# A change to a kernel

A Trainium2 kernel in raw Bass. Each change is traced through the code before it is run; then its result is given, and at the end why.

## The inputs

The reference program's inputs, by name, type and shape:

~~~text
x: float32 [6250, 64]
src: int32 [206250]
dst: int32 [206250]
edge_attr_4: float32 [206250, 4]
L0_gnn_WM: float32 [4, 128, 64]
L0_gnn_bM: float32 [4, 64]
L0_gnn_WU: float32 [4, 1216, 64]
L0_gnn_bU: float32 [4, 64]
L0_gnn_gamma_t: float32 [4, 64]
L0_gnn_beta_t: float32 [4, 64]
L0_gnn_Wmix: float32 [4, 64, 64]
L0_gnn_bmix: float32 [4, 64]
L0_gnn_gamma_o: float32 [4, 64]
L0_gnn_beta_o: float32 [4, 64]
~~~

## The kernel

This version passes the check below. Parts that the changes do not touch are left out, as marked.

~~~python
import math
from contextlib import ExitStack
import concourse.bass as bass
from concourse import mybir
F32, I32, BF16 = mybir.dt.float32, mybir.dt.int32, mybir.dt.bfloat16
ALU = mybir.AluOpType
ACT = mybir.ActivationFunctionType
AX = mybir.AxisListType
ds = bass.ds
P = 128
N = 6250
E = 206250
D = 64
LAYERS = 4
AGGS = 6
DELTA = 2.5
EPS = 1e-5
TILES = -(-N // P)
TT = TILES + 1
HALF = TT // 2
DUMMY = TILES
LAST = N - (TILES - 1) * P
FC = HALF * P
VALID = ((HALF - 1) * P + LAST, (HALF - 1) * P)
BLOCK = 550
BLOCKS = E // BLOCK
SEARCHES = TILES + 1
ROUND = 64
WIN_STEP, WIN = 16, ROUND + 16
WINDOWS = E // WIN_STEP + 1
WIN_DIRECT = (E - WIN) // WIN_STEP + 1
TAIL0 = WIN_DIRECT * WIN_STEP
TAIL_REAL = E - TAIL0
TAIL = (WINDOWS - WIN_DIRECT - 1) * WIN_STEP + WIN
GROUP, SLOTS = 7, 3
BODY = GROUP * SLOTS
ITERS = -(-(ROUND + -(-E // P)) // BODY)
COLS = ITERS * BODY
FLATC = COLS + ROUND
COUNTING = max(ROUND + 2, ITERS)
BIG_TILES = -(-(E // (ROUND + 1)) // P)
BIG_GROUP = 4
BINS = ROUND + 2
BT = BINS * TILES
SCAN_CHUNKS = 7
SCAN = BT // SCAN_CHUNKS
PAY = D + 4
HUGE = 3.0e38
WIDE = 4 * P
FULL = VALID[1] // WIDE
A_AB, A_U, A_U0, A_MIX, A_BM, A_COL = 0, 128, 704, 768, 832, 896
A_ALL = A_COL + 6
NU = 3 * AGGS // 2
W_AB, W_U0, W_MIX, W_BM, W_COL, W_U = 0, 256, 384, 512, 576, 582
W_ALL = W_U + (2 * NU + 1) * D
C_BMIX, C_GT, C_BT, C_GO, C_BO, C_BU = (W_COL + i for i in range(6))
PAIRS = [(5, 0), (1, 2), (4, 3)]
def build(nc, x, src, dst, WM, bM, WU, bU, gamma_t, beta_t, Wmix, bmix, gamma_o, beta_o, out):
    assert E == BLOCKS * BLOCK and BLOCKS <= 512
    assert BT == SCAN * SCAN_CHUNKS and SCAN <= 512 and VALID[1] == FULL * WIDE
    windows = nc.dram_tensor("windows", (WINDOWS, WIN), I32).ap()
    pos_d = nc.dram_tensor("pos_d", (TILES * P, PAY), F32).ap()
    table = nc.dram_tensor("table", (TILES * P, 2 * D), F32).ap()
    with ExitStack() as ctx:
        def sb(name, shape, dt=F32):
            return ctx.enter_context(nc.sbuf_tensor(name, shape, dt))
        def sem(name):
            return ctx.enter_context(nc.semaphore(name))
# ... lines 69 to 73 left out
        tiny = sb("tiny", [P, 1])
        epsc = sb("epsc", [P, 1])
        weights = sb("weights", [P, LAYERS + 1, A_ALL])
        W = sb("W", [P, W_ALL])
        flat = sb("flat", [P, 3, FLATC], I32)
        colo = sb("colo", [1, TT], I32)
        nid = sb("nid", [P, TILES], I32)
        rank_i = sb("rank_i", [P, TILES], I32)
        scal = sb("scal", [P, 8, TT])
        DEG, RDEN, HAS, AMP, ATT, TMP0, TMP1, LEN = (scal[:, k, :] for k in range(8))
        XP = sb("XP", [P, TILES, PAY])
        acc = sb("acc", [P, 2, TT, 2 * D])
        SS, MM = acc[:, 0, :, :], acc[:, 1, :, :]
        MS = sb("MS", [P, TT, 2 * D])
        B = sb("B", [P, TT, D])
        hT = sb("hT", [P, FC])
        HU = sb("HU", [P, TT, D])
        HUT = sb("HUT", [P, FC])
# ... lines 92 to 94 left out
        SM = sb("SM", [P, 2 * D])
        QM = sb("QM", [P, 2 * D])
        XB = sb("XB", [P, 3 * D])
        MMH = sb("MMH", [P, 2 * D])
        VS = sb("VS", [P, 2 * D])
        negid = sb("negid", [P, P])
        ident = D3[:, 0:P]
        WS = sb("WS", [P, P])
        sums_u = sb("sums_u", [P, HALF])
        sums_o = sb("sums_o", [P, FULL + 1])
        col = sb("col", [P, 16])
        Z = MS[:, :, :].rearrange("p t f -> p (t f)")[:, 0:FC]
        OT = MS[:, :, :].rearrange("p t f -> p (t f)")[:, FC:2 * FC]
        AGT = MS[:, 0:9, :].rearrange("p (c s) n -> p c (s n)", c=3)
        JUNK = HU[:, :, :].rearrange("p t f -> p (t f)")
        bank = [ctx.enter_context(nc.psum_tensor(f"bank{i}", [P, 512], F32)) for i in range(8)]
# ... lines 111 to 116 left out
        LT = sb("LT", [64, 1])
        LT2 = sb("LT2", [P, 1])
        used = [0]
        def small(n, dt=F32, rows=P):
            used[0] += n
            assert used[0] <= FC
            v = HUT[0:rows, used[0] - n:used[0]]
            return v if dt == F32 else v.bitcast(dt)
        nd = small(SEARCHES)
        ndi = small(SEARCHES, I32)
        c1 = small(SEARCHES)
        c2 = small(SEARCHES)
        blki = small(SEARCHES, I32)
        rp = small(SEARCHES)
        key = small(TILES)
        binsi = small(COUNTING, I32)
        start_i = small(TILES, I32)
        win_i = small(TILES, I32)
        offb = small(4 * TILES, I32).rearrange("p (k t) -> p k t", k=4)
        body_k = small(COUNTING)
        tail_i = small(TAIL, I32, rows=1)
        flatHU = HU[:, :, :].rearrange("p t f -> p (t f)")
# ... lines 139 to 147 left out
        flatMS = MS[:, :, :].rearrange("p t f -> p (t f)")
# ... lines 149 to 152 left out
        shrug = B[:, :, :].rearrange("p t f -> p (t f)")[:, 0:10 * BLOCK // 2].bitcast(BF16).rearrange("p (s b) -> p s b", b=BLOCK)
        onehot = flatMS[:, 4096:4096 + BT // 2].bitcast(BF16)
        before = flatMS[:, 0:BT]
        pack = acc[:, :, :, :].rearrange("p a t f -> p (a t f)")[:, 0:TT * 3 * ROUND].bitcast(I32).rearrange("p (t w) -> p t w", w=3 * ROUND)
        past = HU[:, 0:TILES, :].bitcast(I32)
        pay = XP
        names = ("passed big_reset big_mx big_mx2 big_ready big_found big_rows kb_done big_v big_next big_added ld_x ld_w ld_smp smp_done smp_ps c1_done win_st tail_ld "
                 "pool_c dve_c c2_done hot_done ps1 ps1_used ps2 rank_done pos_ld win_ld lenT lt_done colps colo_done "
                 "packed flat_done turns_done its_c sc_pos xp_act h0_done h0_ps h0_ev v a "
                 "w_now w_rest a_ps b_ps b_done tab_ready tab_sc idx_ready added cls "
                 "tile_in v_ps var_done vs_done turned agt hu_ps hut_done mean_done sq_done var_sum fold_ps "
                 "aff1 ws_done zb_done leaky mix_ps z_done ot_done aff2 r_done h_next root fin_ps fin_ev fin_sc").split()
        S = {n: sem(n) for n in names}
        gat = [sem(f"gathered{i}") for i in range(SLOTS)]
        blk_s = [sem(f"block_found{i}") for i in range(7)]
        def wait(eng, s, value):
            eng.wait_ge(S[s] if isinstance(s, str) else s, value)
            if not isinstance(value, int):
                eng.sem_inc(S["passed"])
        def chained(eng, name):
            n = [0]
            def step(ins):
                n[0] += 1
                ins.then_inc(S[name], 1)
                eng.wait_ge(S[name], n[0])
            return step
# ... lines 179 to 181 left out
        BIG_STEPS = 17
        STEPS_ALL = 8
        h3 = hT[:, :].rearrange("p (j n) -> p j n", n=P)
# ... lines 185 to 189 left out
        steps = [slice(m * WIDE, min((m + 1) * WIDE, FC)) for m in range(FULL + 1)]
        def load_offsets(dve, c0):
            _, values = nc.values_load_multi_w_load_instructions(
                flat[0:1, 2, ds(c0, GROUP)], engines=[mybir.EngineType.DVE], min_val=0, max_val=DUMMY * 2 * D,
                skip_runtime_bounds_check_because="flat holds tile numbers up to DUMMY, times 2 * D")
            return values
        @block.sync
        def _(sp):
            with nc.allow_non_contiguous_dma(reason="one sample of each block"):
                sp.dma_start(samples_i[0:1, :], bass.AP(dst.tensor, 0, [[E, 1], [BLOCK, BLOCKS]])).then_inc(S["ld_smp"], 16)
            sp.wait_ge(S["dve_c"], 1)
            full = N // TILES
            sp.dma_start(pay[0:full, :, 0:D], x[0:full * TILES, :].rearrange("(p i) f -> p i f", i=TILES)).then_inc(S["ld_x"], 16)
            rest = N - full * TILES
            sp.dma_start(pay[full:full + 1, 0:rest, 0:D], x[full * TILES:N, :].rearrange("(p i) f -> p i f", p=1)).then_inc(S["ld_x"], 16)
            even = WIN_DIRECT // 16 * 16
            sp.dma_start(windows[0:even, :], bass.AP(src.tensor, 0, [[WIN_STEP, even], [1, WIN]])).then_inc(S["win_st"], 16)
            sp.dma_start(windows[even:WIN_DIRECT, :],
                         bass.AP(src.tensor, even * WIN_STEP, [[WIN_STEP, WIN_DIRECT - even], [1, WIN]])).then_inc(S["win_st"], 16)
            sp.dma_start(tail_i[0:1, 0:TAIL_REAL], src[TAIL0:E].rearrange("(p f) -> p f", p=1)).then_inc(S["tail_ld"], 16)
            sp.wait_ge(S["tail_ld"], 16)
            for i in range(WINDOWS - WIN_DIRECT):
                sp.dma_start(windows[WIN_DIRECT + i:WIN_DIRECT + i + 1, :],
                             tail_i[0:1, i * WIN_STEP:i * WIN_STEP + WIN]).then_inc(S["win_st"], 16)
            sp.wait_ge(S["sc_pos"], 16 * TILES)
            sp.dma_start(XP[:, :, :], pos_d.rearrange("(t p) f -> p t f", p=P)).then_inc(S["pos_ld"], 16)
            sp.wait_ge(S["fin_sc"], 16 * TILES)
        @block.scalar
        def _(act):
            act.wait_ge(S["dve_c"], 1)
            for h in range(2):
                r = slice(64 * h, 64 * h + 64)
                w = weights[r, 0:LAYERS, :]
                act.dma_start(w[:, :, A_AB:A_AB + 64], WM[:, 0:64, :].rearrange("l k n -> k l n")).then_inc(S["ld_w"], 16)
                act.dma_start(w[:, :, A_AB + 64:A_AB + 128], WM[:, 64:128, :].rearrange("l k n -> k l n")).then_inc(S["ld_w"], 16)
                act.dma_start(w[:, :, A_U0:A_U0 + 64], WU[:, 0:64, :].rearrange("l k n -> k l n")).then_inc(S["ld_w"], 16)
                act.dma_start(w[:, :, A_MIX:A_MIX + 64], Wmix.rearrange("l k n -> k l n")).then_inc(S["ld_w"], 16)
                for c, pair in enumerate(PAIRS):
                    for s in range(3):
                        k0 = 64 + s * AGGS * D + pair[h] * D
                        o = A_U + c * 192 + s * 64
                        act.dma_start(w[:, :, o:o + 64], WU[:, k0:k0 + D, :].rearrange("l k n -> k l n")).then_inc(S["ld_w"], 16)
                with nc.allow_non_contiguous_dma(reason="one value per partition"):
                    for o, v in ((C_BMIX, bmix), (C_GT, gamma_t), (C_BT, beta_t), (C_GO, gamma_o), (C_BO, beta_o), (C_BU, bU)):
                        act.dma_start(w[:, :, A_COL - W_COL + o:A_COL - W_COL + o + 1], v.rearrange("l (k n) -> k l n", n=1)).then_inc(S["ld_w"], 16)
            act.dma_start(weights[:, 0:LAYERS, A_BM:A_BM + D], bass.AP(bM.tensor, 0, [[0, P], [D, LAYERS], [1, D]])).then_inc(S["ld_w"], 16)
            act.wait_ge(S["win_ld"], 1)
            nc.scalar.activation(TMP1, DEG, ACT.Ln, bias=onesf[:, 0:1]).then_inc(S["a"], 1)
            act.wait_ge(S["h0_done"], 1)
            nc.scalar.activation(c1[:, 0:TILES], c2[:, 0:TILES], ACT.Sqrt, bias=epsc[:, :], scale=1.0 / D).then_inc(S["a"], 1)
            for j in range(HALF):
                act.wait_ge(S["h0_ps"], j + 1)
                ins = nc.scalar.copy(hT[:, j * P:(j + 1) * P], bank[2 + j % 2][:, 0:P]).then_inc(S["h0_ev"], 1)
                if j % 4 == 3 or j == HALF - 1:
                    act.wait_ge(S["h0_ev"], j + 1)
                    act.sem_inc(S["h_next"])
            act.wait_ge(S["turns_done"], 1)
            with act.Fori(0, TT) as t:
                o = act.value_load(colo[0:1, ds(t, 1)], min_val=0, max_val=COLS)
                wait(act, "packed", t + 1)
                wait(act, "flat_done", t + 1)
                nc.scalar.copy(flat[:, :, ds(o, ROUND)],
                               pack[:, ds(t, 1), :].rearrange("p t (k j) -> p (t k) j", k=3)).then_inc(S["flat_done"], 1)
            its = act.value_load(turns[0:1, 0:1], min_val=1, max_val=ITERS)
            with act.Fori(0, LAYERS) as l:
                for m in range(FULL + 1):
                    t0, n = 8 * m, min(8, TT - 8 * m)
                    wait(act, "a_ps", l * (FULL + 1) + m + 1)
                    a3 = bank[5 + m % 2][:, 0:n * D].rearrange("p (t f) -> p t f", f=D)
                    nc.scalar.copy(MS[:, t0:t0 + n, 0:D], a3)
                    nc.scalar.activation(MS[:, t0:t0 + n, D:2 * D], a3, ACT.Square).then_inc(S["tab_ready"], 1)
                def tile(t):
                    k = l * TILES + t
                    at = ds(t, 1)
                    flat2 = lambda v: v[:, at, :].rearrange("p t f -> p (t f)")
                    end = act.value_load(colo[0:1, ds(t + 1, 1)], min_val=0, max_val=COLS)
                    wait(act, "added", l * its * BODY + end + 1)
                    s, q, b = sums[:, ds(t * (2 * D), D)], sums[:, ds(t * (2 * D) + D, D)], flat2(B)
                    nc.scalar.mul(QM[:, 0:D], q, RDEN[:, at])
                    nc.scalar.activation(QM[:, D:2 * D], s, ACT.Square, scale=RDEN[:, at])
                    nc.scalar.mul(XB[:, 0:D], b, DEG[:, at])
                    nc.scalar.mul(XB[:, D:2 * D], b, HAS[:, at])
                    nc.scalar.mul(XB[:, 2 * D:3 * D], b, HAS[:, at])
                    nc.scalar.mul(MMH[:, :], flat2(MM), HAS[:, at])
                    nc.scalar.mul(D3[:, P:2 * P], ident, AMP[:, at])
                    nc.scalar.mul(D3[:, 2 * P:3 * P], ident, ATT[:, at])
                    nc.scalar.copy(SM[:, 0:D], s)
                    nc.scalar.mul(SM[:, D:2 * D], s, RDEN[:, at]).then_inc(S["tile_in"], 1)
                    wait(act, "v_ps", k + 1)
                    nc.scalar.activation(VS[:, 0:D], bank[0][:, 0:D], ACT.Relu).then_inc(S["var_done"], 1)
                    wait(act, "var_done", k + 1)
                    nc.scalar.activation(VS[:, D:2 * D], VS[:, 0:D], ACT.Sqrt, bias=tiny[:, :]).then_inc(S["vs_done"], 1)
                    for c in range(3):
                        wait(act, "turned", 3 * k + c + 1)
                        nc.scalar.copy(AGT[:, c, :], bank[1 + c][:, 0:3 * P]).then_inc(S["agt"], 1)
# ... lines 285 to 295 left out
                def norm(n, src, scale2):
                    wait(act, "mean_done", l * 2 + n + 1)
                    nc.scalar.activation(JUNK[:, 0:VALID[1]], src[:, 0:VALID[1]], ACT.Square, bias=c_nmu,
                                         accum_out=c_sq[:, 0:1])
                    nc.scalar.activation(JUNK[0:64, rest], src[0:64, rest], ACT.Square, bias=c_nmu[0:64, :],
                                         accum_out=c_sq[0:64, 1:2]).then_inc(S["sq_done"], 1)
                    wait(act, "var_sum", l * 2 + n + 1)
                    nc.scalar.activation(c_std, c_var, ACT.Sqrt, bias=epsc[:, :], scale=scale2 / N).then_inc(S["root"], 1)
# ... lines 304 to 313 left out
        def _(pool):
# ... lines 315 to 338 left out
            for t in range(TILES):
                nc.gpsimd.indirect_dma_start(pack[:, t, 0:WIN], None, windows,
                                             bass.IndirectOffsetOnAxis(ap=win_i[:, t:t + 1], axis=0)).then_inc(blk_s[t // 7], 16)
            pool.wait_ge(S["turns_done"], 1)
            more = pool.value_load(extra[0:1, 0:1], min_val=0, max_val=E // ROUND)
            its = pool.value_load(turns[0:1, 0:1], min_val=1, max_val=ITERS)
            with pool.Fori(0, LAYERS) as l:
                for t in range(TILES):
                    if t % 8 == 0:
                        wait(pool, "tab_ready", l * (FULL + 1) + t // 8 + 1)
                    nc.gpsimd.indirect_dma_start(table, bass.IndirectOffsetOnAxis(ap=nid[:, t:t + 1], axis=0),
                                                 MS[:, t, :], None).then_inc(S["tab_sc"], 16)
                wait(pool, "tab_sc", l * (16 * TILES) + 16 * TILES)
# ... lines 352 to 364 left out
                            nc.gpsimd.inc_swdge_sem([S["big_found"], S["big_rows"]], [16, 16 * ROUND], mode="sub")
                            pool.sem_inc(S["big_reset"])
                    pool.sem_inc(S["passed"])
# ... lines 368 to 379 left out
        def _(dve):
            step = chained(dve, "v")
            def take_next_table_weights(l):
                now = weights[:, l:l + 1, :] if isinstance(l, int) else weights[:, ds(l, 1), :]
                now = now.rearrange("p l w -> p (l w)")
                for h in range(2):
                    r = slice(64 * h, 64 * h + 64)
                    nc.vector.tensor_copy(W[r, W_AB + 64 * h:W_AB + 64 * h + 64], now[r, A_AB:A_AB + D])
                    nc.vector.tensor_copy(W[r, W_AB + P + 64 * h:W_AB + P + 64 * h + 64], now[r, A_AB + D:A_AB + 2 * D])
                nc.vector.tensor_copy(W[:, W_BM:W_BM + D], now[:, A_BM:A_BM + D]).then_inc(S["w_now"], 1)
            nc.vector.memset(onesf[:, :], 1.0)
            nc.vector.memset(ones_bf[:, :], 1.0)
            nc.vector.memset(tiny[:, :], 1e-30)
            nc.vector.memset(epsc[:, :], EPS)
            nc.vector.memset(tail_i[0:1, :], 0)
            nc.vector.memset(W[:, :], 0.0)
            nc.vector.memset(sums_u[:, :], 0.0)
            nc.vector.memset(sums_o[:, :], 0.0)
            nc.vector.memset(col[:, :], 0.0)
            nc.vector.memset(scal[:, :, :], 0.0)
            nc.vector.memset(flat[:, 0:2, :], 0)
            nc.vector.memset(flat[:, 2, :], DUMMY * 2 * D)
            nc.vector.memset(pack[:, DUMMY, 0:2 * ROUND], 0)
            nc.vector.memset(weights[:, LAYERS, :], 0.0)
            nc.vector.memset(pay[96:128, :, :], 0.0).then_inc(S["dve_c"], 1)
            dve.wait_ge(S["dve_c"], 1)
            nc.vector.nop().then_inc(S["flat_done"], 1)
            nc.vector.nop().then_inc(S["big_added"], 1)
            nc.vector.nop().then_inc(S["added"], 1)
            nc.vector.nop().then_inc(S["hut_done"], 1)
            dve.wait_ge(S["ld_smp"], 16)
            nc.vector.tensor_copy(samples[0:1, :], samples_i[0:1, :]).then_inc(S["smp_done"], 1)
            dve.wait_ge(S["pool_c"], 6)
            nc.vector.tensor_copy(binsf[:, :], binsi[:, :])
            nc.vector.tensor_scalar(below_bf[:, :], junk[:, 0:P], -1.0, None, ALU.mult)
            step(nc.vector.tensor_copy(nd[:, :], ndi[:, :]))
            nc.vector.tensor_scalar(negid[:, :], ident, -1.0, None, ALU.mult)
# ... lines 417 to 420 left out
            dve.wait_ge(S["smp_ps"], 1)
            for i in range(SEARCHES):
                ins = nc.vector.tensor_scalar(shrug[:, i % 10, 0:BLOCKS], bank[7][:, 0:BLOCKS], nd[:, i:i + 1], 0.0,
                                              ALU.is_lt, ALU.add, accum_out=c1[:, i:i + 1])
                if i % 10 == 9:
                    step(ins)
                    r = slice(i - 9, i + 1)
                    step(nc.vector.tensor_scalar(c1[:, r], c1[:, r], -1.0, 0.0, ALU.add, ALU.max))
                    nc.vector.tensor_copy(blki[:, r], c1[:, r]).then_inc(S["c1_done"], 1)
# ... lines 430 to 461 left out
            nc.vector.tensor_copy(rank_i[:, :], c2[:, 0:TILES]).then_inc(S["rank_done"], 1)
            dve.wait_ge(S["pos_ld"], 16)
            XC = XP[:, :, :].rearrange("p t f -> p f t")
            nc.vector.tensor_copy(DEG[:, 0:TILES], XC[:, D + 2, :])
# ... lines 466 to 471 left out
            x3 = XP[:, :, 0:D]
            h0 = B[:, 0:TILES, :]
            b3 = [P, TILES, D]
            mean, dev = c1[:, 0:TILES], c2[:, 0:TILES]
            sq3 = flatMS[:, 0:TILES * D].rearrange("p (t f) -> p t f", f=D)
            nc.vector.memset(B[:, TILES, :], 0.0)
            step(nc.vector.tensor_reduce(mean, x3, AX.X, ALU.add))
            step(nc.vector.tensor_scalar(mean, mean, 1.0 / D, None, ALU.mult))
            step(nc.vector.tensor_tensor(h0, x3, mean.unsqueeze(2).to_broadcast(b3), ALU.subtract))
            step(nc.vector.tensor_tensor(sq3, h0, h0, ALU.mult))
            nc.vector.tensor_reduce(dev, sq3, AX.X, ALU.add).then_inc(S["h0_done"], 1)
            dve.wait_ge(S["ld_w"], 16 * (2 * (4 + NU + 6) + 1))
            take_next_table_weights(0)
            dve.wait_ge(S["lenT"], 1)
            nc.vector.tensor_reduce(LT[0:TILES, :], bank[0][0:TILES, 0:P], AX.X, ALU.max).then_inc(S["lt_done"], 1)
            nc.vector.tensor_reduce(LT2[:, :], DEG, AX.X, ALU.max).then_inc(S["big_mx"], 1)
            dve.wait_ge(S["a"], 2)
            step(nc.vector.reciprocal(rp[:, 0:TILES], mean))
            step(nc.vector.tensor_tensor(h0, h0, rp[:, 0:TILES].unsqueeze(2).to_broadcast(b3), ALU.mult))
            nc.vector.tensor_scalar(B[:, :, :], B[:, :, :], 0.0, None, ALU.max).then_inc(S["h0_done"], 1)
            dve.wait_ge(S["big_mx2"], 1)
            step(nc.vector.tensor_reduce(LT2[0:1, :], bank[0][0:1, P:2 * P], AX.X, ALU.max))
            step(nc.vector.tensor_scalar(extra[0:1, :], LT2[0:1, :], -1.0, 0.0, ALU.add, ALU.max))
# ... lines 495 to 501 left out
            nc.vector.tensor_copy(turns[0:1, :], turns_f[0:1, :]).then_inc(S["turns_done"], 1)
# ... lines 503 to 527 left out
            nc.vector.tensor_copy(idx[:, :], flat[:, 0, 0:BODY]).then_inc(S["idx_ready"], SLOTS)
# ... lines 529 to 535 left out
                        def step(ins):
                            count[0] += 1
                            ins.then_inc(S["big_v"], 1)
                            wait(dve, "big_v", n * BIG_STEPS + count[0])
# ... lines 540 to 565 left out
                            nc.vector.tensor_copy(big_idx, nxt[:, ds(q * BIG_GROUP, BIG_GROUP)]).then_inc(S["big_next"], 1)
# ... lines 567 to 576 left out
                    nc.vector.tensor_scalar(kb[:, :], kb[:, :], float(ROUND), None, ALU.add).then_inc(S["kb_done"], 1)
# ... lines 578 to 581 left out
                def step(ins):
                    n_step[0] += 1
                    ins.then_inc(S["cls"], 1)
                    wait(dve, "cls", l * STEPS_ALL + n_step[0])
# ... lines 586 to 597 left out
                nc.vector.tensor_copy(W[:, W_COL:W_U], now[:, A_COL:A_ALL]).then_inc(S["w_rest"], 1)
# ... lines 599 to 620 left out
                def norm(n, parts, scale2, gam, bet):
                    wait(dve, "fold_ps", l * 5 + 2 * n + 1 + (n > 0))
                    step(nc.vector.tensor_reduce(c_sum, bank[7][:, 0:parts], AX.X, ALU.add))
                    nc.vector.tensor_scalar(c_nmu, c_sum, -1.0 / N, None, ALU.mult).then_inc(S["mean_done"], 1)
                    wait(dve, "fold_ps", l * 5 + 2 * n + 2 + (n > 0))
                    nc.vector.tensor_reduce(c_var, bank[7][:, 0:2], AX.X, ALU.add).then_inc(S["var_sum"], 1)
                    wait(dve, "root", l * 2 + n + 1)
                    step(nc.vector.reciprocal(c_rstd, c_std))
                    step(nc.vector.tensor_scalar(c_scale, c_rstd, W[:, gam:gam + 1], math.sqrt(scale2), ALU.mult, ALU.mult))
                    return nc.vector.scalar_tensor_tensor(c_bias, c_nmu, c_scale, W[:, bet:bet + 1], ALU.mult, ALU.add)
# ... lines 631 to 653 left out
                    nc.vector.tensor_tensor(hT[:, r], OT[:, r], hT[:, r], ALU.add).then_inc(S["h_next"], 1)
# ... lines 655 to 661 left out
        def _(pe):
            pe.wait_ge(S["smp_done"], 1)
            pe.wait_ge(S["dve_c"], 1)
            nc.tensor.matmul(bank[7][:, 0:BLOCKS], onesf[0:1, 0:P], samples[0:1, :], start=True, stop=True).then_inc(S["smp_ps"], 1)
            pe.wait_ge(S["hot_done"], 1)
            for k in range(SCAN_CHUNKS):
                nc.tensor.matmul(bank[k][:, 0:SCAN], ones_bf[:, :], onehot[:, k * SCAN:(k + 1) * SCAN],
                                 start=True, stop=True).then_inc(S["ps1"], 1)
            for k in range(SCAN_CHUNKS):
                pe.wait_ge(S["ps1_used"], k + 1)
                nc.tensor.matmul(bank[k][:, 0:SCAN], below_bf[:, :], onehot[:, k * SCAN:(k + 1) * SCAN],
                                 start=True, stop=True).then_inc(S["ps2"], 1)
            pe.wait_ge(S["win_ld"], 1)
            nc.tensor.transpose(bank[0][0:TILES, 0:P], LEN[:, 0:TILES], ident).then_inc(S["lenT"], 1)
            pe.wait_ge(S["lt_done"], 1)
            nc.tensor.matmul(bank[1][0:1, 0:TT], LT[0:TILES, :], prefix[0:TILES, :], start=True, stop=True).then_inc(S["colps"], 1)
            pe.wait_ge(S["big_mx"], 1)
            nc.tensor.transpose(bank[0][0:1, P:2 * P], LT2[:, :], ident).then_inc(S["big_mx2"], 1)
            pe.wait_ge(S["h0_done"], 2)
            for j in range(HALF):
                if j >= 2:
                    pe.wait_ge(S["h0_ev"], j - 1)
                nc.tensor.transpose(bank[2 + j % 2][:, 0:P], B[:, 2 * j:2 * j + 2, :], ident).then_inc(S["h0_ps"], 1)
            with pe.Fori(0, LAYERS) as l:
                def project(out_bank, w, ready, done):
                    for m, r in enumerate(steps):
                        if ready == "tab_ready":
                            wait(pe, "h_next", l * len(steps) + m + 1)
                        if m >= 2:
                            wait(pe, ready, l * (FULL + 1) + m - 1)
                        for j in range(r.start // P, r.stop // P):
                            o = (j % 4) * P
                            ins = nc.tensor.matmul(bank[out_bank + m % 2][:, o:o + P], h3[:, j, :], W[:, w:w + P], start=True, stop=True)
                        ins.then_inc(S[done], 1)
                wait(pe, "w_now", l + 1)
                project(5, W_AB, "tab_ready", "a_ps")
                project(1, W_AB + P, "b_done", "b_ps")
                wait(pe, "b_done", (l + 1) * (FULL + 1))
                wait(pe, "w_rest", l + 1)
                def tile(t, half, last):
                    k = l * TILES + t
                    wait(pe, "tile_in", k + 1)
                    nc.tensor.matmul(bank[0][:, 0:D], ident, QM[:, 0:D], start=True, stop=False)
                    nc.tensor.matmul(bank[0][:, 0:D], negid[:, :], QM[:, D:2 * D], start=False, stop=True).then_inc(S["v_ps"], 1)
                    nc.tensor.matmul(bank[1][:, 0:3 * P], SM[:, :], D3[:, :], start=True, stop=False)
                    nc.tensor.matmul(bank[1][:, 0:3 * P], XB[:, 0:2 * D], D3[:, :], start=False, stop=True).then_inc(S["turned"], 1)
                    nc.tensor.matmul(bank[2][:, 0:3 * P], MMH[:, :], D3[:, :], start=True, stop=False)
                    nc.tensor.matmul(bank[2][:, 0:3 * P], XB[:, D:3 * D], D3[:, :], start=False, stop=True).then_inc(S["turned"], 1)
                    wait(pe, "vs_done", k + 1)
                    nc.tensor.matmul(bank[3][:, 0:3 * P], VS[:, :], D3[:, :], start=True, stop=True).then_inc(S["turned"], 1)
                    for c in range(3):
                        wait(pe, "agt", 3 * k + c + 1)
                        for i in range(3):
                            w = W_U + (2 * (3 * c + i) + (1 - half)) * D
                            ins = nc.tensor.matmul(bank[4][:, 0:P], W[:, w:w + P], AGT[:, c, i * P:(i + 1) * P],
                                                   start=False, stop=last and c == 2 and i == 2)
                    if last:
                        ins.then_inc(S["hu_ps"], 1)
                def own(j):
                    nc.tensor.matmul(bank[4][:, 0:P], W[:, W_U0:W_U0 + P], hT[:, ds(j * P, P)], start=True, stop=False)
# ... lines 722 to 749 left out
_INS = ["x", "src", "dst", "WM", "bM", "WU", "bU", "gamma_t", "beta_t", "Wmix", "bmix", "gamma_o", "beta_o"]
def kernel(**inputs):
# ... lines 752 to 756 left out
    for name in _INS:
        a = np.ascontiguousarray(inputs[name if name in ("x", "src", "dst") else "L0_gnn_" + name])
        arrays[f"in_{name}"] = a
        args.append(nc.dram_tensor(f"in_{name}", a.shape, mybir.dt.from_np(a.dtype), kind="ExternalInput").ap())
    out = nc.dram_tensor("out_x", (N, D), F32, kind="ExternalOutput").ap()
# ... lines 762 to 765 left out
~~~

## The check

Each version is built for the chip and then run in the instruction-level simulator with its race detector on. The run must end, and the outputs must be finite and agree with the reference within bounds. A version can fail by a data race, a semaphore race, a deadlock, NaN or inf, wrong values, a read of memory that it has not written, or a refusal by the build. The simulator fills memory that was never written with NaN and refuses most reads of bytes that still belong to an earlier tile.

## Change 1, to the kernel above

~~~diff
--- before.py
+++ after.py
@@ -128,6 +128,7 @@
         c2 = small(SEARCHES)
         blki = small(SEARCHES, I32)
         rp = small(SEARCHES)
+        ndh = small(SEARCHES)
         key = small(TILES)
         binsi = small(COUNTING, I32)
         start_i = small(TILES, I32)
@@ -150,16 +151,18 @@
         samples = flatHU[0:1, BLOCKS:2 * BLOCKS]
         found = flatMS[:, 0:7 * BLOCK].rearrange("p (s b) -> p s b", b=BLOCK).bitcast(I32)
         junk = flatMS[:, 7 * BLOCK:7 * BLOCK + P]
-        shrug = B[:, :, :].rearrange("p t f -> p (t f)")[:, 0:10 * BLOCK // 2].bitcast(BF16).rearrange("p (s b) -> p s b", b=BLOCK)
+        flatB = B[:, :, :].rearrange("p t f -> p (t f)")
+        shrug = flatB[:, 0:10 * BLOCK // 2].bitcast(BF16).rearrange("p (s b) -> p s b", b=BLOCK)
+        signs = flatB[:, 5 * BLOCK:5 * BLOCK + BLOCKS].bitcast(BF16).rearrange("p (s b) -> p s b", s=2)
         onehot = flatMS[:, 4096:4096 + BT // 2].bitcast(BF16)
         before = flatMS[:, 0:BT]
         pack = acc[:, :, :, :].rearrange("p a t f -> p (a t f)")[:, 0:TT * 3 * ROUND].bitcast(I32).rearrange("p (t w) -> p t w", w=3 * ROUND)
         past = HU[:, 0:TILES, :].bitcast(I32)
         pay = XP
-        names = ("passed big_reset big_mx big_mx2 big_ready big_found big_rows kb_done big_v big_next big_added ld_x ld_w ld_smp smp_done smp_ps c1_done win_st tail_ld "
+        names = ("passed big_reset big_mx big_mx2 big_ready big_found big_rows kb_done big_v big_next big_added ld_x ld_w ld_smp smp_done smp_ps ndh_done c1_ps c1_done win_st tail_ld "
                  "pool_c dve_c c2_done hot_done ps1 ps1_used ps2 rank_done pos_ld win_ld lenT lt_done colps colo_done "
                  "packed flat_done turns_done its_c sc_pos xp_act h0_done h0_ps h0_ev v a "
-                 "w_now w_rest a_ps b_ps b_done tab_ready tab_sc idx_ready added cls "
+                 "w_now w_rest a_ps b_ps b_done tab_ready tab_first tab_sc idx_ready added cls "
                  "tile_in v_ps var_done vs_done turned agt hu_ps hut_done mean_done sq_done var_sum fold_ps "
                  "aff1 ws_done zb_done leaky mix_ps z_done ot_done aff2 r_done h_next root fin_ps fin_ev fin_sc").split()
         S = {n: sem(n) for n in names}
@@ -202,6 +205,23 @@
             sp.dma_start(pay[0:full, :, 0:D], x[0:full * TILES, :].rearrange("(p i) f -> p i f", i=TILES)).then_inc(S["ld_x"], 16)
             rest = N - full * TILES
             sp.dma_start(pay[full:full + 1, 0:rest, 0:D], x[full * TILES:N, :].rearrange("(p i) f -> p i f", p=1)).then_inc(S["ld_x"], 16)
+            for h in range(2):
+                r = slice(64 * h, 64 * h + 64)
+                w = weights[r, 0:LAYERS, :]
+                sp.dma_start(w[:, :, A_AB:A_AB + 64], WM[:, 0:64, :].rearrange("l k n -> k l n")).then_inc(S["ld_w"], 16)
+                sp.dma_start(w[:, :, A_AB + 64:A_AB + 128], WM[:, 64:128, :].rearrange("l k n -> k l n")).then_inc(S["ld_w"], 16)
+                sp.dma_start(w[:, :, A_U0:A_U0 + 64], WU[:, 0:64, :].rearrange("l k n -> k l n")).then_inc(S["ld_w"], 16)
+                sp.dma_start(w[:, :, A_MIX:A_MIX + 64], Wmix.rearrange("l k n -> k l n")).then_inc(S["ld_w"], 16)
+                for c, pair in enumerate(PAIRS):
+                    for s in range(3):
+                        k0 = 64 + s * AGGS * D + pair[h] * D
+                        o = A_U + c * 192 + s * 64
+                        sp.dma_start(w[:, :, o:o + 64], WU[:, k0:k0 + D, :].rearrange("l k n -> k l n")).then_inc(S["ld_w"], 16)
+                with nc.allow_non_contiguous_dma(reason="one value per partition"):
+                    for o, v in ((C_BMIX, bmix), (C_GT, gamma_t), (C_BT, beta_t), (C_GO, gamma_o), (C_BO, beta_o), (C_BU, bU)):
+                        sp.dma_start(w[:, :, A_COL - W_COL + o:A_COL - W_COL + o + 1], v.rearrange("l (k n) -> k l n", n=1)).then_inc(S["ld_w"], 16)
+            sp.dma_start(weights[:, 0:LAYERS, A_BM:A_BM + D], bass.AP(bM.tensor, 0, [[0, P], [D, LAYERS], [1, D]])).then_inc(S["ld_w"], 16)
+            sp.wait_ge(S["c2_done"], SEARCHES)
             even = WIN_DIRECT // 16 * 16
             sp.dma_start(windows[0:even, :], bass.AP(src.tensor, 0, [[WIN_STEP, even], [1, WIN]])).then_inc(S["win_st"], 16)
             sp.dma_start(windows[even:WIN_DIRECT, :],
@@ -211,38 +231,41 @@
             for i in range(WINDOWS - WIN_DIRECT):
                 sp.dma_start(windows[WIN_DIRECT + i:WIN_DIRECT + i + 1, :],
                              tail_i[0:1, i * WIN_STEP:i * WIN_STEP + WIN]).then_inc(S["win_st"], 16)
+            sp.wait_ge(S["tab_ready"], FULL + 1)
+            sp.dma_start(table.rearrange("(p i) f -> p i f", i=TILES), MS[:, 0:TILES, :]).then_inc(S["tab_first"], 16)
             sp.wait_ge(S["sc_pos"], 16 * TILES)
-            sp.dma_start(XP[:, :, :], pos_d.rearrange("(t p) f -> p t f", p=P)).then_inc(S["pos_ld"], 16)
+            sp.dma_start(XP[:, :, :], pos_d.rearrange("(p t) f -> p t f", t=TILES)).then_inc(S["pos_ld"], 16)
             sp.wait_ge(S["fin_sc"], 16 * TILES)
         @block.scalar
         def _(act):
-            act.wait_ge(S["dve_c"], 1)
-            for h in range(2):
-                r = slice(64 * h, 64 * h + 64)
-                w = weights[r, 0:LAYERS, :]
-                act.dma_start(w[:, :, A_AB:A_AB + 64], WM[:, 0:64, :].rearrange("l k n -> k l n")).then_inc(S["ld_w"], 16)
-                act.dma_start(w[:, :, A_AB + 64:A_AB + 128], WM[:, 64:128, :].rearrange("l k n -> k l n")).then_inc(S["ld_w"], 16)
-                act.dma_start(w[:, :, A_U0:A_U0 + 64], WU[:, 0:64, :].rearrange("l k n -> k l n")).then_inc(S["ld_w"], 16)
-                act.dma_start(w[:, :, A_MIX:A_MIX + 64], Wmix.rearrange("l k n -> k l n")).then_inc(S["ld_w"], 16)
-                for c, pair in enumerate(PAIRS):
-                    for s in range(3):
-                        k0 = 64 + s * AGGS * D + pair[h] * D
-                        o = A_U + c * 192 + s * 64
-                        act.dma_start(w[:, :, o:o + 64], WU[:, k0:k0 + D, :].rearrange("l k n -> k l n")).then_inc(S["ld_w"], 16)
-                with nc.allow_non_contiguous_dma(reason="one value per partition"):
-                    for o, v in ((C_BMIX, bmix), (C_GT, gamma_t), (C_BT, beta_t), (C_GO, gamma_o), (C_BO, beta_o), (C_BU, bU)):
-                        act.dma_start(w[:, :, A_COL - W_COL + o:A_COL - W_COL + o + 1], v.rearrange("l (k n) -> k l n", n=1)).then_inc(S["ld_w"], 16)
-            act.dma_start(weights[:, 0:LAYERS, A_BM:A_BM + D], bass.AP(bM.tensor, 0, [[0, P], [D, LAYERS], [1, D]])).then_inc(S["ld_w"], 16)
+            def to_features(turn):
+                act.wait_ge(S["h0_done"], 2 * turn + 1)
+                nc.scalar.activation(c1[:, 0:TILES], c2[:, 0:TILES], ACT.Sqrt, bias=epsc[:, :], scale=1.0 / D).then_inc(S["a"], 1)
+                for j in range(HALF):
+                    act.wait_ge(S["h0_ps"], turn * HALF + j + 1)
+                    nc.scalar.copy(hT[:, j * P:(j + 1) * P], bank[2 + j % 2][:, 0:P]).then_inc(S["h0_ev"], 1)
+                    if turn == 1 and (j % 4 == 3 or j == HALF - 1):
+                        act.wait_ge(S["h0_ev"], HALF + j + 1)
+                        act.sem_inc(S["h_next"])
+            def to_table(m, l):
+                t0, n = 8 * m, min(8, TT - 8 * m)
+                wait(act, "a_ps", l * (FULL + 1) + m + 1)
+                a3 = bank[5 + m % 2][:, 0:n * D].rearrange("p (t f) -> p t f", f=D)
+                nc.scalar.copy(MS[:, t0:t0 + n, 0:D], a3)
+                nc.scalar.activation(MS[:, t0:t0 + n, D:2 * D], a3, ACT.Square).then_inc(S["tab_ready"], 1)
+            act.wait_ge(S["smp_ps"], 1)
+            act.wait_ge(S["ndh_done"], 1)
+            for i in range(SEARCHES):
+                if i >= 2:
+                    act.wait_ge(S["c1_ps"], i - 1)
+                nc.scalar.activation(signs[:, i % 2, :], bank[7][:, 0:BLOCKS], ACT.Sign, bias=ndh[:, i:i + 1], scale=-1.0,
+                                     accum_out=c1[:, i:i + 1]).then_inc(S["c1_ps"], 1)
+            to_features(0)
+            for m in range(FULL + 1):
+                to_table(m, 0)
             act.wait_ge(S["win_ld"], 1)
             nc.scalar.activation(TMP1, DEG, ACT.Ln, bias=onesf[:, 0:1]).then_inc(S["a"], 1)
-            act.wait_ge(S["h0_done"], 1)
-            nc.scalar.activation(c1[:, 0:TILES], c2[:, 0:TILES], ACT.Sqrt, bias=epsc[:, :], scale=1.0 / D).then_inc(S["a"], 1)
-            for j in range(HALF):
-                act.wait_ge(S["h0_ps"], j + 1)
-                ins = nc.scalar.copy(hT[:, j * P:(j + 1) * P], bank[2 + j % 2][:, 0:P]).then_inc(S["h0_ev"], 1)
-                if j % 4 == 3 or j == HALF - 1:
-                    act.wait_ge(S["h0_ev"], j + 1)
-                    act.sem_inc(S["h_next"])
+            to_features(1)
             act.wait_ge(S["turns_done"], 1)
             with act.Fori(0, TT) as t:
                 o = act.value_load(colo[0:1, ds(t, 1)], min_val=0, max_val=COLS)
@@ -252,12 +275,9 @@
                                pack[:, ds(t, 1), :].rearrange("p t (k j) -> p (t k) j", k=3)).then_inc(S["flat_done"], 1)
             its = act.value_load(turns[0:1, 0:1], min_val=1, max_val=ITERS)
             with act.Fori(0, LAYERS) as l:
-                for m in range(FULL + 1):
-                    t0, n = 8 * m, min(8, TT - 8 * m)
-                    wait(act, "a_ps", l * (FULL + 1) + m + 1)
-                    a3 = bank[5 + m % 2][:, 0:n * D].rearrange("p (t f) -> p t f", f=D)
-                    nc.scalar.copy(MS[:, t0:t0 + n, 0:D], a3)
-                    nc.scalar.activation(MS[:, t0:t0 + n, D:2 * D], a3, ACT.Square).then_inc(S["tab_ready"], 1)
+                with act.If(l > 0):
+                    for m in range(FULL + 1):
+                        to_table(m, l)
                 def tile(t):
                     k = l * TILES + t
                     at = ds(t, 1)
@@ -342,13 +362,15 @@
             pool.wait_ge(S["turns_done"], 1)
             more = pool.value_load(extra[0:1, 0:1], min_val=0, max_val=E // ROUND)
             its = pool.value_load(turns[0:1, 0:1], min_val=1, max_val=ITERS)
+            pool.wait_ge(S["tab_first"], 16)
             with pool.Fori(0, LAYERS) as l:
-                for t in range(TILES):
-                    if t % 8 == 0:
-                        wait(pool, "tab_ready", l * (FULL + 1) + t // 8 + 1)
-                    nc.gpsimd.indirect_dma_start(table, bass.IndirectOffsetOnAxis(ap=nid[:, t:t + 1], axis=0),
-                                                 MS[:, t, :], None).then_inc(S["tab_sc"], 16)
-                wait(pool, "tab_sc", l * (16 * TILES) + 16 * TILES)
+                with pool.If(l > 0):
+                    for t in range(TILES):
+                        if t % 8 == 0:
+                            wait(pool, "tab_ready", l * (FULL + 1) + t // 8 + 1)
+                        nc.gpsimd.indirect_dma_start(table, bass.IndirectOffsetOnAxis(ap=nid[:, t:t + 1], axis=0),
+                                                     MS[:, t, :], None).then_inc(S["tab_sc"], 16)
+                    wait(pool, "tab_sc", l * (16 * TILES))
                 with pool.If(more > 0):
                     with pool.Fori(0, more) as k:
                         with pool.Fori(0, BIG_TILES) as t:
@@ -387,46 +409,65 @@
                     nc.vector.tensor_copy(W[r, W_AB + 64 * h:W_AB + 64 * h + 64], now[r, A_AB:A_AB + D])
                     nc.vector.tensor_copy(W[r, W_AB + P + 64 * h:W_AB + P + 64 * h + 64], now[r, A_AB + D:A_AB + 2 * D])
                 nc.vector.tensor_copy(W[:, W_BM:W_BM + D], now[:, A_BM:A_BM + D]).then_inc(S["w_now"], 1)
+            def clear():
+                nc.vector.memset(tiny[:, :], 1e-30)
+                nc.vector.memset(epsc[:, :], EPS)
+                nc.vector.memset(W[:, :], 0.0)
+                nc.vector.memset(sums_u[:, :], 0.0)
+                nc.vector.memset(sums_o[:, :], 0.0)
+                nc.vector.memset(col[:, :], 0.0)
+                nc.vector.memset(scal[:, :, :], 0.0)
+                nc.vector.memset(flat[:, 0:2, :], 0)
+                nc.vector.memset(flat[:, 2, :], DUMMY * 2 * D)
+                nc.vector.memset(pack[:, DUMMY, 0:2 * ROUND], 0)
+                step(nc.vector.memset(weights[:, LAYERS, :], 0.0))
+                nc.vector.nop().then_inc(S["flat_done"], 1)
+                nc.vector.nop().then_inc(S["big_added"], 1)
+                nc.vector.nop().then_inc(S["added"], 1)
+                nc.vector.nop().then_inc(S["hut_done"], 1)
+            def layer_norm(turn):
+                x3 = XP[:, :, 0:D]
+                h0 = B[:, 0:TILES, :]
+                b3 = [P, TILES, D]
+                mean, dev = c1[:, 0:TILES], c2[:, 0:TILES]
+                sq3 = flatMS[:, 0:TILES * D] if turn == 0 else flatHU[:, 0:TILES * D]
+                sq3 = sq3.rearrange("p (t f) -> p t f", f=D)
+                step(nc.vector.tensor_reduce(mean, x3, AX.X, ALU.add))
+                step(nc.vector.tensor_scalar(mean, mean, 1.0 / D, None, ALU.mult))
+                if turn == 0:
+                    nc.vector.memset(B[:, TILES, :], 0.0)
+                else:
+                    dve.wait_ge(S["h0_ev"], HALF)
+                step(nc.vector.tensor_tensor(h0, x3, mean.unsqueeze(2).to_broadcast(b3), ALU.subtract))
+                step(nc.vector.tensor_tensor(sq3, h0, h0, ALU.mult))
+                nc.vector.tensor_reduce(dev, sq3, AX.X, ALU.add).then_inc(S["h0_done"], 1)
+                dve.wait_ge(S["a"], 2 * turn + 1)
+                step(nc.vector.reciprocal(rp[:, 0:TILES], mean))
+                step(nc.vector.tensor_tensor(h0, h0, rp[:, 0:TILES].unsqueeze(2).to_broadcast(b3), ALU.mult))
+                nc.vector.tensor_scalar(B[:, :, :], B[:, :, :], 0.0, None, ALU.max).then_inc(S["h0_done"], 1)
             nc.vector.memset(onesf[:, :], 1.0)
             nc.vector.memset(ones_bf[:, :], 1.0)
-            nc.vector.memset(tiny[:, :], 1e-30)
-            nc.vector.memset(epsc[:, :], EPS)
-            nc.vector.memset(tail_i[0:1, :], 0)
-            nc.vector.memset(W[:, :], 0.0)
-            nc.vector.memset(sums_u[:, :], 0.0)
-            nc.vector.memset(sums_o[:, :], 0.0)
-            nc.vector.memset(col[:, :], 0.0)
-            nc.vector.memset(scal[:, :, :], 0.0)
-            nc.vector.memset(flat[:, 0:2, :], 0)
-            nc.vector.memset(flat[:, 2, :], DUMMY * 2 * D)
-            nc.vector.memset(pack[:, DUMMY, 0:2 * ROUND], 0)
-            nc.vector.memset(weights[:, LAYERS, :], 0.0)
             nc.vector.memset(pay[96:128, :, :], 0.0).then_inc(S["dve_c"], 1)
-            dve.wait_ge(S["dve_c"], 1)
-            nc.vector.nop().then_inc(S["flat_done"], 1)
-            nc.vector.nop().then_inc(S["big_added"], 1)
-            nc.vector.nop().then_inc(S["added"], 1)
-            nc.vector.nop().then_inc(S["hut_done"], 1)
             dve.wait_ge(S["ld_smp"], 16)
             nc.vector.tensor_copy(samples[0:1, :], samples_i[0:1, :]).then_inc(S["smp_done"], 1)
             dve.wait_ge(S["pool_c"], 6)
             nc.vector.tensor_copy(binsf[:, :], binsi[:, :])
             nc.vector.tensor_scalar(below_bf[:, :], junk[:, 0:P], -1.0, None, ALU.mult)
             step(nc.vector.tensor_copy(nd[:, :], ndi[:, :]))
+            nc.vector.tensor_scalar(ndh[:, :], nd[:, :], -0.5, None, ALU.add).then_inc(S["ndh_done"], 1)
             nc.vector.tensor_scalar(negid[:, :], ident, -1.0, None, ALU.mult)
             nc.vector.tensor_copy(fold[:, 0:64], ident[:, 0:64])
             step(nc.vector.tensor_copy(fold[:, 64:128], ident[:, 64:128]))
             nc.vector.tensor_tensor(fold[:, 0:64], ident[:, 0:64], ident[:, 64:128], ALU.add)
             step(nc.vector.tensor_tensor(fold[:, 64:128], ident[:, 0:64], ident[:, 64:128], ALU.add))
-            dve.wait_ge(S["smp_ps"], 1)
-            for i in range(SEARCHES):
-                ins = nc.vector.tensor_scalar(shrug[:, i % 10, 0:BLOCKS], bank[7][:, 0:BLOCKS], nd[:, i:i + 1], 0.0,
-                                              ALU.is_lt, ALU.add, accum_out=c1[:, i:i + 1])
-                if i % 10 == 9:
-                    step(ins)
-                    r = slice(i - 9, i + 1)
-                    step(nc.vector.tensor_scalar(c1[:, r], c1[:, r], -1.0, 0.0, ALU.add, ALU.max))
-                    nc.vector.tensor_copy(blki[:, r], c1[:, r]).then_inc(S["c1_done"], 1)
+            for g in range(SEARCHES // 10):
+                dve.wait_ge(S["c1_ps"], 10 * g + 10)
+                r = slice(10 * g, 10 * g + 10)
+                step(nc.vector.tensor_scalar(c1[:, r], c1[:, r], 0.5, 0.5 * BLOCKS - 1.0, ALU.mult, ALU.add))
+                step(nc.vector.tensor_scalar(c1[:, r], c1[:, r], 0.0, None, ALU.max))
+                nc.vector.tensor_copy(blki[:, r], c1[:, r]).then_inc(S["c1_done"], 1)
+                if g == 1:
+                    clear()
             for i in range(SEARCHES):
                 dve.wait_ge(blk_s[i % 7], 16 * (i // 7 + 1))
                 if i >= 10:
@@ -459,7 +500,13 @@
                 step(nc.vector.tensor_tensor(before[:, r], before[:, r], bank[k][:, 0:SCAN], ALU.add))
             step(nc.vector.tensor_tensor(before, before, onehot, ALU.mult))
             step(nc.vector.tensor_reduce(c2[:, 0:TILES], before.rearrange("p (c i) -> p i c", i=TILES), AX.X, ALU.add))
-            nc.vector.tensor_copy(rank_i[:, :], c2[:, 0:TILES]).then_inc(S["rank_done"], 1)
+            step(nc.vector.tensor_copy(rank_i[:, :], c2[:, 0:TILES]))
+            nc.vector.tensor_scalar(start_i[:, :], rank_i[:, :], P.bit_length() - 1, None, ALU.arith_shift_right)
+            step(nc.vector.tensor_scalar(win_i[:, :], rank_i[:, :], P - 1, None, ALU.bitwise_and))
+            nc.vector.scalar_tensor_tensor(rank_i[:, :], win_i[:, :], float(TILES), start_i[:, :], ALU.mult, ALU.add).then_inc(S["rank_done"], 1)
+            dve.wait_ge(S["ld_w"], 16 * (2 * (4 + NU + 6) + 1))
+            take_next_table_weights(0)
+            layer_norm(0)
             dve.wait_ge(S["pos_ld"], 16)
             XC = XP[:, :, :].rearrange("p t f -> p f t")
             nc.vector.tensor_copy(DEG[:, 0:TILES], XC[:, D + 2, :])
@@ -469,26 +516,10 @@
             for k in range(4):
                 nc.vector.tensor_scalar(offb[:, k, :], start_i[:, :], 8 >> k, None, ALU.bitwise_and)
             nc.vector.tensor_copy(nid[:, :], XC[:, D, :])
-            x3 = XP[:, :, 0:D]
-            h0 = B[:, 0:TILES, :]
-            b3 = [P, TILES, D]
-            mean, dev = c1[:, 0:TILES], c2[:, 0:TILES]
-            sq3 = flatMS[:, 0:TILES * D].rearrange("p (t f) -> p t f", f=D)
-            nc.vector.memset(B[:, TILES, :], 0.0)
-            step(nc.vector.tensor_reduce(mean, x3, AX.X, ALU.add))
-            step(nc.vector.tensor_scalar(mean, mean, 1.0 / D, None, ALU.mult))
-            step(nc.vector.tensor_tensor(h0, x3, mean.unsqueeze(2).to_broadcast(b3), ALU.subtract))
-            step(nc.vector.tensor_tensor(sq3, h0, h0, ALU.mult))
-            nc.vector.tensor_reduce(dev, sq3, AX.X, ALU.add).then_inc(S["h0_done"], 1)
-            dve.wait_ge(S["ld_w"], 16 * (2 * (4 + NU + 6) + 1))
-            take_next_table_weights(0)
+            layer_norm(1)
             dve.wait_ge(S["lenT"], 1)
             nc.vector.tensor_reduce(LT[0:TILES, :], bank[0][0:TILES, 0:P], AX.X, ALU.max).then_inc(S["lt_done"], 1)
             nc.vector.tensor_reduce(LT2[:, :], DEG, AX.X, ALU.max).then_inc(S["big_mx"], 1)
-            dve.wait_ge(S["a"], 2)
-            step(nc.vector.reciprocal(rp[:, 0:TILES], mean))
-            step(nc.vector.tensor_tensor(h0, h0, rp[:, 0:TILES].unsqueeze(2).to_broadcast(b3), ALU.mult))
-            nc.vector.tensor_scalar(B[:, :, :], B[:, :, :], 0.0, None, ALU.max).then_inc(S["h0_done"], 1)
             dve.wait_ge(S["big_mx2"], 1)
             step(nc.vector.tensor_reduce(LT2[0:1, :], bank[0][0:1, P:2 * P], AX.X, ALU.max))
             step(nc.vector.tensor_scalar(extra[0:1, :], LT2[0:1, :], -1.0, 0.0, ALU.add, ALU.max))
@@ -660,6 +691,18 @@
                                         XPx[:, 2 * j:2 * j + n, :], ALU.add).then_inc(S["fin_ev"], 1)
         @block.tensor
         def _(pe):
+            def to_features(turn):
+                pe.wait_ge(S["h0_done"], 2 * turn + 2)
+                for j in range(HALF):
+                    if turn or j >= 2:
+                        pe.wait_ge(S["h0_ev"], turn * HALF + j - 1)
+                    nc.tensor.transpose(bank[2 + j % 2][:, 0:P], B[:, 2 * j:2 * j + 2, :], ident).then_inc(S["h0_ps"], 1)
+            def project(m, out_bank, w, done):
+                r = steps[m]
+                for j in range(r.start // P, r.stop // P):
+                    o = (j % 4) * P
+                    ins = nc.tensor.matmul(bank[out_bank + m % 2][:, o:o + P], h3[:, j, :], W[:, w:w + P], start=True, stop=True)
+                ins.then_inc(S[done], 1)
             pe.wait_ge(S["smp_done"], 1)
             pe.wait_ge(S["dve_c"], 1)
             nc.tensor.matmul(bank[7][:, 0:BLOCKS], onesf[0:1, 0:P], samples[0:1, :], start=True, stop=True).then_inc(S["smp_ps"], 1)
@@ -671,31 +714,32 @@
                 pe.wait_ge(S["ps1_used"], k + 1)
                 nc.tensor.matmul(bank[k][:, 0:SCAN], below_bf[:, :], onehot[:, k * SCAN:(k + 1) * SCAN],
                                  start=True, stop=True).then_inc(S["ps2"], 1)
+            to_features(0)
+            for m, r in enumerate(steps):
+                pe.wait_ge(S["h0_ev"], r.stop // P)
+                if m >= 2:
+                    pe.wait_ge(S["tab_ready"], m - 1)
+                project(m, 5, W_AB, "a_ps")
             pe.wait_ge(S["win_ld"], 1)
             nc.tensor.transpose(bank[0][0:TILES, 0:P], LEN[:, 0:TILES], ident).then_inc(S["lenT"], 1)
             pe.wait_ge(S["lt_done"], 1)
             nc.tensor.matmul(bank[1][0:1, 0:TT], LT[0:TILES, :], prefix[0:TILES, :], start=True, stop=True).then_inc(S["colps"], 1)
             pe.wait_ge(S["big_mx"], 1)
             nc.tensor.transpose(bank[0][0:1, P:2 * P], LT2[:, :], ident).then_inc(S["big_mx2"], 1)
-            pe.wait_ge(S["h0_done"], 2)
-            for j in range(HALF):
-                if j >= 2:
-                    pe.wait_ge(S["h0_ev"], j - 1)
-                nc.tensor.transpose(bank[2 + j % 2][:, 0:P], B[:, 2 * j:2 * j + 2, :], ident).then_inc(S["h0_ps"], 1)
+            to_features(1)
             with pe.Fori(0, LAYERS) as l:
-                def project(out_bank, w, ready, done):
-                    for m, r in enumerate(steps):
-                        if ready == "tab_ready":
-                            wait(pe, "h_next", l * len(steps) + m + 1)
+                wait(pe, "w_now", l + 1)
+                with pe.If(l > 0):
+                    for m in range(FULL + 1):
+                        wait(pe, "h_next", l * len(steps) + m + 1)
                         if m >= 2:
-                            wait(pe, ready, l * (FULL + 1) + m - 1)
-                        for j in range(r.start // P, r.stop // P):
-                            o = (j % 4) * P
-                            ins = nc.tensor.matmul(bank[out_bank + m % 2][:, o:o + P], h3[:, j, :], W[:, w:w + P], start=True, stop=True)
-                        ins.then_inc(S[done], 1)
-                wait(pe, "w_now", l + 1)
-                project(5, W_AB, "tab_ready", "a_ps")
-                project(1, W_AB + P, "b_done", "b_ps")
+                            wait(pe, "tab_ready", l * (FULL + 1) + m - 1)
+                        project(m, 5, W_AB, "a_ps")
+                for m in range(FULL + 1):
+                    wait(pe, "h_next", l * len(steps) + m + 1)
+                    if m >= 2:
+                        wait(pe, "b_done", l * (FULL + 1) + m - 1)
+                    project(m, 1, W_AB + P, "b_ps")
                 wait(pe, "b_done", (l + 1) * (FULL + 1))
                 wait(pe, "w_rest", l + 1)
                 def tile(t, half, last):
~~~

### Trace

1. The diff, hunk by hunk.
 - `small`: a new `ndh` in HUT, so later views, `tail_i` among them, move by 50 columns.
 - Views: `flatB`, `shrug`, and a new `signs` in B.
 - Semaphores: `ndh_done`, `c1_ps`, `tab_first`.
 - sync: weight loads move here; the windows stores wait for `c2_done`; the first `table` is stored from MS; `pos_d` is read as `(p t)`.
 - scalar: the first search runs as Sign; `to_features(0)`, seven `to_table`, Ln, `to_features(1)`; in the loop `to_table` is skipped for layer 0.
 - gpsimd: the table scatter runs only for l > 0, and `tab_sc` waits for l * 16 * TILES.
 - vector: `clear()`, two `layer_norm` calls, a new `rank_i` formula, and no memset of `tail_i`.
 - tensor: `to_features` twice, an early projection to banks 5 and 6, and in the loop A for l > 0 followed by B to banks 1 and 2.

2. Sizes. TILES=49, TT=50, HALF=25, FC=3200, FULL=6, seven steps, BLOCKS=375. `signs` takes B columns 2750 to 3124 of 3200, which are 750 bf16, two rows of 375. `shrug` ends at 2749, so there is no overlap. The visible `small` views sum to about 1,100 of 3,200 columns, so the assert holds.

3. Does Sign count the same thing? `ndh` = nd - 0.5, and the input is -dst + nd - 0.5, never zero for integers. The sum is 2c - 375; times 0.5 plus 186.5 gives c - 1. Reuse of `signs[:, i % 2]`: i=2 waits `c1_ps` >= 1, i=49 waits 48, which is the completion of i-2. The vector engine waits 10, 20, ..., 50 before it reads c1. The arithmetic and order agree.

4. Are the moved memsets early enough? `clear()` runs at g=1. Its last memset is stepped, and the four seed nops follow. The visible users of `epsc`, `W`, `flat` and `scal` come after `h0_done`, `w_now` or `pos_ld`, all later on the vector queue. Weight loads touch layers 0 to 3, while the memset touches index LAYERS.

5. The removed `nc.vector.memset(tail_i[0:1, :], 0)`. WINDOWS=12891, WIN_DIRECT=12886, TAIL0=206176, TAIL_REAL=74, TAIL=144. The load writes columns 0 to 73. The store for i=0 reads 0 to 79, and i=4 reads 64 to 143. Columns 74 to 143 have no printed writer any more. They are int32, moved by DMA into `windows` and gathered into `pack`; entries past a node's degree have to be masked anyway, since a window also holds other nodes' sources. Fill bytes have no NaN meaning in an int32 view. The masking lines are left out. This stays an open risk of G.

6. The rank permutation. `rank_i` = (rank & 127) * 49 + (rank >> 7), and XP[p, t] is read from row p*49+t. Rank r therefore lands at p = r & 127, t = r >> 7, as before. Both operands are at most 6,271, exact in fp32. The step on `win_i` also follows the shift into `start_i`.

7. The first table. x sits at XP[p, i] = node p*49+i, and `table` is stored as `(p i)`, so row = node id. Node 6249 is p=127, i=26, and the rest of that partition is zeroed. Can the XP reload overwrite x during `layer_norm(0)`? The sync queue waits `tab_ready` >= 7 first, which follows `h0_done` and so the last read of x in that call. Closed by `sp.wait_ge(S["tab_ready"], FULL + 1)`.

8. Counts. `a` is 1 (Sqrt), 2 (Ln), 3 (Sqrt), and the vector engine waits 1 then 3. `h0_done` reaches 1 and 2, then 3 and 4; scalar waits 1 and 3, tensor 2 and 4. Before the layer loop `h_next` rises only in turn 1, seven times. `a_ps` for layer 0 is 7, then l*7+m+1 continues. `tab_sc` at l=1 waits 784, which is 49*16. No deadlock shows here.

9. Turn 1 on banks 2 and 3. j=0 waits `h0_ev` >= 24, while bank 2 was last read by turn 0's j=24, which needs 25. The vector engine's `dve.wait_ge(S["h0_ev"], HALF)` precedes `h0_done` 4, so that gap is covered. hT is safe too: the seven `a_ps` waits on scalar precede the turn-1 copies.

10. After turn 1 the tensor engine enters the loop with l=0. The last transpose, j=24, writes bank[2 + 0] = bank 2 after waiting `h0_ev` >= 48. It is read by scalar's `nc.scalar.copy(hT[:, j * P:(j + 1) * P], bank[2 + j % 2][:, 0:P])`, whose completion makes `h0_ev` 50 and only then `h_next` 7. What holds back the next writer of bank 2?

11. At l=0 the A projection is skipped. `w_now` >= 1 was met long ago. B with m=0 waits `h_next` >= 1 and writes bank 1. B with m=1 waits `h_next` >= 2 and has no `b_done` wait, since m < 2. `project(1, 1, W_AB + P, "b_ps")` then writes bank[1 + 1] = bank 2, columns 0 to 511. `h_next` is 2 once turn-1 copies 0 to 7 are done; the wait `h0_ev` >= 48 already implies 23 copies of turn 1. So m=1 needs nothing about copy 24.

12. Was it ordered before? The old loop ran `project(5, W_AB, "tab_ready", "a_ps")` first, whose m=6 waited `h_next` >= 7 and so copy 24. The `If(l > 0)` removes that edge for layer 0, and the early projection sits before turn 1, so it gives none. The PSUM page of the Trainium skill says a TensorE write and a ScalarE read of one bank and quadrant collide, with no arbitration by hardware. Here the bytes overlap as well: columns 0 to 127 on all partitions.

13. Could another wait close it? m=2 waits `b_done` >= 1 and comes after m=1. `w_rest` and the full `b_done` wait come after B. Between the last transpose and m=1 stand only the `w_now` and `h_next` waits and four matmuls into bank 1. No edge from copy 24 to that write exists on any path shown.

14. Weighing. The bank 2 overlap is unordered in every run, so a detector that follows semaphore edges should report it. The unwritten `tail_i` columns come earlier in time but are integers moved by DMA, and their effect depends on lines left out (further_rounds and kernel also). The forecast is a data race on bank 2 between layer 0's B projection m=1 and the scalar copy of j=24, with a read of unwritten memory as the second candidate.

Verdict before the run: it fails with a data race (chance of passing: 6 in 100).

### Result

The version read memory that it had not written, or went out of bounds.

~~~text
RuntimeError: Attempt to read data for sbuf tensor HUT (id: 26) accessed memory that's partially uninitialized
~~~

## Trying a fix

Step 5 names it: `tail_i` lies in HUT, and the store for i=0 reads columns 0 to 79 where the load wrote 0 to 73. The memset must return before `dve_c`. Steps 11 to 13's bank 2 overlap, hidden until now, needs its own edge.

~~~diff
--- before.py
+++ after.py
@@ -448,4 +448,5 @@
             nc.vector.memset(onesf[:, :], 1.0)
             nc.vector.memset(ones_bf[:, :], 1.0)
+            nc.vector.memset(tail_i[0:1, :], 0)
             nc.vector.memset(pay[96:128, :, :], 0.0).then_inc(S["dve_c"], 1)
             dve.wait_ge(S["ld_smp"], 16)
@@ -507,4 +508,5 @@
             dve.wait_ge(S["ld_w"], 16 * (2 * (4 + NU + 6) + 1))
             take_next_table_weights(0)
+            dve.wait_ge(S["ld_x"], 32)
             layer_norm(0)
             dve.wait_ge(S["pos_ld"], 16)
@@ -728,4 +730,6 @@
             nc.tensor.transpose(bank[0][0:1, P:2 * P], LT2[:, :], ident).then_inc(S["big_mx2"], 1)
             to_features(1)
+            pe.wait_ge(S["h0_ev"], 2 * HALF)
+            pe.wait_ge(S["turns_done"], 1)
             with pe.Fori(0, LAYERS) as l:
                 wait(pe, "w_now", l + 1)
~~~

The memset fills all 144 columns before sync, which waits for `dve_c`, loads the first 74. `h0_ev` at 50 puts copy 24 before bank 2's next write. `turns_done` likely follows the unprinted read of `colps` in bank 1, and `ld_x` at 32 covers the early read of XP. All counts are reached without the layer loop, so no deadlock is expected. Left-out uses of HU, where the second `sq3` now lies, remain a risk. Chance of passing: 69 in 100.

The patched version passed the check.

The run confirms that the restored memset ends the unwritten read; the patched version was not run on a chip. It cures that fault. The try's "must return before `dve_c`" is too strong: `clear()` is likely another place, since sync now loads `tail_i` only after `c2_done`, whose increments are in left-out lines. The `turns_done` and `ld_x` waits guess at left-out lines and may add spare order; layer 0's B projection loses its early start. No run tested a hunk alone, but of the added lines only the memset writes HUT; the others are waits.

## Why change 1 failed

The check lists a read of memory that the version has not written, and here it refused a read through an int32 view. Before the change the memset, ahead of `dve_c`, had filled all of `tail_i` when sync loaded the first 74 columns.

On a chip the 70 words would hold leftovers that go to `windows` and can be gathered into `pack`. Whether they alter a result depends on masking in lines left out, so harm is unclear (not run).

The trace in hindsight. Step 5 found the place with the right numbers, then left it as no more than an open risk: "Fill bytes have no NaN meaning in an int32 view." It assumed the check works through NaN values. The DMA for i=0 is itself the forbidden read, on every run and before layer 0. Step 14 ranked it second on the same ground and by a later masking that cannot undo the read.

Steps 10 to 13 hold as a reading of the code: nothing printed orders B with m=1 on bank 2 after the copy of j=24. No run shows it, since the failing run ended on the earlier fault. The patched version adds that edge with `pe.wait_ge(S["h0_ev"], 2 * HALF)`.

Step 11 passed over bank 1 at m=0. `colps` is written there, and skipping A in layer 0 also drops the edge through `turns_done`. The reader is left out, so a second race is only likely; `pe.wait_ge(S["turns_done"], 1)` likely covers it.

Step 7 did not ask whether x has landed before `layer_norm(0)` reads XP. No printed wait of the vector engine names `ld_x`; a left-out line may order it, and the patched version waits for 32. Step 2's sum is 997, not about 1,100.

To carry over. When a change drops a memset of a staging buffer, compare the columns that the remaining writes fill with those that every later instruction or DMA reads. Under this check a DMA that reads one unwritten integer column of an SBUF buffer fails, even if its value might be masked later.
